# A change to a kernel

A Trainium2 kernel in raw Bass. Each change is traced through the code before it is run; then its result is given, and at the end why.

## The inputs

From the reference program:

~~~python
kernel_name = 'mk_recurrent_d2_jaxref_r4_040c70'
~~~

The reference program's inputs, by name, type and shape:

~~~text
L0_attn_x: float32 [1, 2048, 512]
L0_attn_Wk: float32 [512, 512]
L0_attn_Wv: float32 [512, 512]
L0_attn_Wr: float32 [512, 512]
L0_attn_Wo: float32 [512, 512]
L0_attn_tm_k: float32 [1, 1, 512]
L0_attn_tm_v: float32 [1, 1, 512]
L0_attn_tm_r: float32 [1, 1, 512]
L0_attn_time_decay: float32 [512]
L0_attn_time_first: float32 [512]
L0_attn_ln_g: float32 [512]
L0_attn_ln_b: float32 [512]
L0_ffn_gate_w: float32 [2, 512]
L0_ffn_w_gate: float32 [2, 2048, 512]
L0_ffn_w_up: float32 [2, 2048, 512]
L0_ffn_w_down: float32 [2, 512, 2048]
L1_attn_Wq_sem: float32 [512, 512]
L1_attn_Wk_sem: float32 [512, 128]
L1_attn_Wq_geo: float32 [512, 512]
L1_attn_Wk_geo: float32 [512, 128]
L1_attn_Wv: float32 [512, 256]
L1_attn_Wo: float32 [1024, 512]
L1_attn_logit_scale: float32 [16]
L1_ffn_shared_w1: float32 [2, 512, 352]
L1_ffn_shared_b1: float32 [2, 352]
L1_ffn_shared_w2: float32 [2, 352, 512]
L1_ffn_shared_b2: float32 [2, 512]
L1_ffn_routed_w1: float32 [16, 512, 352]
L1_ffn_routed_b1: float32 [16, 352]
L1_ffn_routed_w2: float32 [16, 352, 512]
L1_ffn_routed_b2: float32 [16, 512]
L1_ffn_centroids: float32 [16, 512]
L1_ffn_bias: float32 [16]
~~~

## The kernel

This version passes the check below. Parts that the changes do not touch are left out, as marked.

~~~python
from contextlib import ExitStack
import concourse.bass as bass
from concourse import mybir
F32 = mybir.dt.float32
F32R = mybir.dt.float32r
ALU = mybir.AluOpType
ACT = mybir.ActivationFunctionType
AX = mybir.AxisListType
P = 128
D = 512
KC = D // P
T = 2048
NT = T // P
TB = 4
BLK = T // TB
TPB = BLK // P
WCOLS = 3072
H, HKV, DV = 16, 4, 64
MBLK, NPOOL, WIN = 64, 28, 256
HI, LO = 0, 1
PASSES = [(HI, HI), (HI, LO), (LO, HI)]
# ... lines 22 to 30 stand in the diff
        return self.ctx.enter_context(self.nc.psum_tensor(f"{self.tag}_ps_{name}", shape, dt))
# ... lines 32 to 40 stand in the diff
    def __call__(self, ins):
# ... lines 42 to 44 left out
def shared_experts_stage(nc, A, router, keep, xnT_dram, rows_dram, base_dram):
    FC, G = 3, 2
# ... lines 47 to 58 stand in the diff
        s_ahead = a.sem("kv_w_loaded")
# ... lines 60 to 67 left out
        s_yadd = a.sem("y_added")
# ... lines 69 to 98 stand in the diff
                for f in range(FC):
                    pool.wait_ge(s_hhi, k * FC + f + 1)
                    nc.gpsimd.tensor_tensor(h[k % 2][LO][:, f, :], h32[f][:], f32(h[k % 2][HI][:, f, :]),
# ... lines 102 to 106 left out
        def _(act):
# ... lines 108 to 113 left out
            for k in range(G * TB):
# ... lines 115 to 117 left out
                for f in range(FC):
                    act.wait_ge(s_hid, k * FC + f + 1)
# ... lines 120 to 125 stand in the diff
                        act.wait_ge(s_y, (k - 1) * TPB)
                    nc.scalar.copy(h[k % 2][HI][:, f, :], h32[f][:]).then_inc(s_hhi, 1)
# ... lines 128 to 130 left out
        def _(dve):
# ... lines 132 to 134 left out
            for k in range(G * TB):
# ... lines 136 to 143 left out
        def _(pe):
            def hidden(k):
                g, tb = k // TB, k % TB
                pe.wait_ge(s_w, g + 1)
                for f in range(FC):
                    if k:
                        pe.wait_ge(s_h32, (k - 1) * FC + f + 1)
# ... lines 151 to 157 left out
            def down(k):
                g = k // TB
                pe.wait_ge(s_h, (k + 1) * FC)
                if k == 0:
                    env.tensor_before_y(pe)
                for tt in range(TPB):
                    if k:
                        pe.wait_ge(s_yadd, (k - 1) * TPB + tt + 1)
                    for f in range(FC):
                        for n, (p, q) in enumerate(PASSES):
                            last = nc.tensor.matmul(yb[tt][:], h[k % 2][p][:, f, tt * P:(tt + 1) * P],
                                                    w[g][q][:, DOWN + f * D:DOWN + (f + 1) * D],
                                                    start=(f == 0 and n == 0), stop=(f == FC - 1 and n == 2))
# ... lines 171 to 179 left out
            for k in range(2, G * TB):
# ... lines 181 to 183 left out
            down(G * TB - 1)
class Stage:
    pass
def logits_tensor(nc, pe, moving, wt, s_wt, yb, lgT, s_lgT, ident, E, ps, s_lg, s_parts=None):
# ... lines 188 to 198 left out
        last = nc.tensor.transpose(ps[:, t, :], lgT[t // TPB][:, t % TPB * P:(t % TPB + 1) * P], ident[0:E, 0:E])
# ... lines 200 to 205 stand in the diff
RG = 16
RW = KC * 2 * P + D
# ... lines 208 to 214 stand in the diff
        consts = a.sb("consts", [P, P + 2 * NT + (2 * RB - 1) * (RP + 1)])
# ... lines 216 to 228 left out
        sel = a.sb("sel", [P, NT])
# ... lines 230 to 252 left out
        s_st = a.sem("stats_step")
# ... lines 254 to 259 left out
        s_out = a.sem("whole_stored")
        s_c = a.sem("chain")
        s_sh = a.sem("shifted")
        s_pre = a.sem("root_table_loaded")
        s_exp = a.sem("exponentials")
        s_cum = a.sem("choices_ready")
# ... lines 266 to 272 stand in the diff
        @block.sync
        def _(sp):
# ... lines 275 to 283 left out
            for b in range(TB):
# ... lines 285 to 287 left out
                sp.dma_start(xT_dram[:, :, cols], whole[:, :, cols]).then_inc(s_out, 16)
            sp.wait_ge(s_wh, NT)
            sp.dma_start(xT_dram[:, :, T - 2 * P:T], tail).then_inc(s_tail, 16)
            sp.wait_ge(s_out, 16 * TB)
# ... lines 292 to 300 left out
        def _(dve):
# ... lines 302 to 305 left out
            def statistics(b):
                if b:
                    dve.wait_ge(s_x[b], 16)
                for t in range(TPB * b, TPB * b + TPB):
                    if b == 0:
                        dve.wait_ge(s_x0[t], 16)
                    nc.vector.bn_stats(stats[:, t, :], y[:, t, :]).then_inc(s_st, 1)
            def aggregate(b):
                for t in range(TPB * b, TPB * b + TPB):
                    dve.wait_ge(s_st, t + 1)
# ... lines 316 to 331 left out
            def choose(b):
                dve.wait_ge(s_dot, TPB * b + TPB)
                link(nc.vector.tensor_scalar(sel[:, tiles(b)], lg[:, tiles(b)], 0.0, None, ALU.is_ge))
                first = TPB * b
                nc.vector.tensor_tensor_scan(cum[:, first + 1:first + TPB + 1], ones[:, 0:TPB], sel[:, tiles(b)],
# ... lines 337 to 393 left out
        def _(act):
# ... lines 395 to 408 left out
            nc.scalar.activation(preset[:], eps[:], ACT.Sqrt).then_inc(s_pre, 1)
# ... lines 410 to 425 left out
        def _(pe):
# ... lines 427 to 433 left out
            def counts(b):
# ... lines 435 to 438 left out
                nc.tensor.matmul(cp, tri, sel[:, tiles(b)], start=True, stop=False)
# ... lines 440 to 457 left out
def routed_ffn_stage(nc, w_dram, xs_dram, ys_dram, ident_dram, keep, xT_dram):
# ... lines 459 to 468 left out
    def tiles(n):
        return RT * (n // NI) + START[n % NI]
# ... lines 471 to 478 stand in the diff
        ident = a.sb("ident", [P, P])
        raw = [a.sb(f"raw{i}", [P, RW]) for i in range(2)]
        w = [[a.sb(f"w{b}{'hl'[s]}", [P, RW], F32R) for s in (HI, LO)] for b in range(RB)]
# ... lines 482 to 484 left out
        hT = [[a.sb(f"hT{i}{'hl'[s]}", [P, QR], F32R) for s in (HI, LO)] for i in range(2)]
# ... lines 486 to 488 left out
        hp = a.ps("h32", [P, QR])
# ... lines 490 to 505 left out
        s_h = a.sem("h_ready")
# ... lines 507 to 514 stand in the diff
            body(0, True, False)
# ... lines 516 to 518 left out
        def walk(i, first, step):
            for j in range(2):
                for u in range(NI):
                    n = NI * j + u
                    entering = list(range(START[u + 1], START[u + 1] + ITEMS[u + 1])) if first and j == 0 and u + 1 < NI else []
# ... lines 524 to 530 left out
        def _(sp):
# ... lines 532 to 546 left out
            def rows_of(dram, t):
                b = BLOCK_OF[t // 2]
                if b == RB - 1:
                    return dram[bass.ds(single_at(), P), :] if dram is xs_dram else dram[t * P:(t + 1) * P, :]
                return dram[bass.ds(row_at(b) + (t - 2 * FIRST_OF[b]) * P, P), :]
            def load_x(t):
                src = rows_of(xs_dram, t)
# ... lines 554 to 566 left out
            sp.wait_ge(keep.scattered, 16 * NT)
# ... lines 568 to 575 left out
            for t in range(8, RT):
# ... lines 577 to 579 left out
            sp.wait_ge(keep.tail_stored, 16)
            sp.wait_ge(s_xt, RT)
# ... lines 582 to 590 stand in the diff
                b = m % RB
# ... lines 592 to 600 left out
        def _(act):
            def fill(i, m, fresh):
                b = m % RB
                act.wait_ge(s_raw[m % 2], 16 * RB * i + 16 * (m // 2 + 1))
                if not fresh:
                    used = FIRST_OF[b] + (RBLOCKS[b] if b < RB - 1 else 1)
                    act.wait_ge(s_y, 2 * RT * i + RT * (m // RB - 1) + min(2 * used, RT))
# ... lines 608 to 616 left out
            def body(i, first, last):
                def step(k, n, j, u, start, entering):
# ... lines 619 to 629 left out
                    if not isinstance(k, int) or k >= 2:
                        act.wait_ge(s_y, 2 * RT * i + tiles(n - 1))
# ... lines 632 to 639 left out
        def _(dve):
# ... lines 641 to 659 left out
            def add(i, n, parts, fresh):
                for tt in parts:
                    g, t = tiles(n) + tt, START[n % NI] + tt
                    dve.wait_ge(s_y, 2 * RT * i + g + 1)
# ... lines 664 to 705 left out
        def _(pe):
# ... lines 707 to 734 left out
            def down(i, k, n, parts):
# ... lines 736 to 738 left out
                for tt in parts:
                    g = tiles(n) + tt
                    if not isinstance(i, int) or 2 * RT * i + g >= 2:
                        pe.wait_ge(s_yadd, 2 * RT * i + g - 1)
# ... lines 743 to 746 left out
            def body(i, first, last):
                def step(k, n, j, u, start, entering):
                    prior = [] if start else list(range(ITEMS[(u - 1) % NI]))
# ... lines 750 to 780 left out
def time_mix_stage(nc, A, keep, xT_dram, ys_dram, x1_dram, rows_dram, xnT_dram):
    TM_K, DECAY, FIRST, LN_G = 0, 3, 4, 5
    K_, V_, R_, O_ = range(4)
# ... lines 784 to 790 stand in the diff
        mix = [a.sb(f"mix{m}", [P, KC, BLK]) for m in range(3)]
# ... lines 792 to 804 left out
        part = [[a.sb(f"part{i}{'hl'[s]}", [P, KC, P], F32R) for s in (HI, LO)] for i in range(2)]
# ... lines 806 to 870 left out
        s_x1s = [a.sem(f"x1_stored{t}") for t in range(TPB)]
# ... lines 872 to 876 left out
        s_ys = [a.sem(f"rows_stored{i}") for i in range(2)]
        s_t = a.sem("rows_turned")
        s_hi = a.sem("hi_ready")
        s_bs = a.sem("block_sums")
# ... lines 881 to 887 stand in the diff
        def need(eng, sem, n):
# ... lines 889 to 894 left out
        def _(sp):
# ... lines 896 to 901 left out
            def store_x1(j):
                sp.wait_ge(s_x1, j + 1)
                sp.dma_start(x1_dram[j * P:(j + 1) * P, :], g[j % TPB][:]).then_inc(s_x1s[j % TPB], 16)
            def store_rows(j):
                sp.wait_ge(s_y, j + 1)
                sp.dma_start(rows_dram[j * P:(j + 1) * P, :], y[j % 2][:]).then_inc(s_ys[j % 2], 16)
            def store_parts(j):
                sp.wait_ge(s_lo, j + 1)
                for s in (HI, LO):
                    sp.dma_start(xnT_dram[s, j, :, :], f32(part[j % 2][s][:]).rearrange("p c n -> p (c n)"))\
# ... lines 912 to 917 stand in the diff
            load_rows(1)
# ... lines 919 to 946 left out
            sp.dma_start(keep.pre[:, 0:WCOLS], A["moe_shared"][0, :, :]).then_inc(s_ahead, 16)
# ... lines 948 to 968 left out
            store_parts(14)
# ... lines 970 to 980 stand in the diff
            def diff(b):
# ... lines 982 to 1007 left out
            def gather(j):
# ... lines 1009 to 1014 stand in the diff
            def add_x(j):
# ... lines 1016 to 1052 left out
        def _(dve):
# ... lines 1054 to 1061 left out
            def blend(m, b):
                sem, done = ((s_mk, s_k), (s_mv, s_v), (s_mr, s_r))[m]
                need(dve, done, KC * b)
                for c in range(KC):
                    if c % 2 == 0:
                        dve.wait_ge(s_d, 2 * b + c // 2 + 1)
                    nc.vector.scalar_tensor_tensor(mix[m][:, c, :], d[c // 2][:, c % 2, :], vec[:, TM_K + m, c:c + 1],
# ... lines 1069 to 1479 left out
def top4_router(nc, A, keep):
    E, TOP = 16, 4
    def router(a, yb):
# ... lines 1483 to 1485 left out
        cen = [a.sb(f"cen{'hl'[s]}", [P, KC, E], F32R) for s in (HI, LO)]
# ... lines 1487 to 1496 left out
        sel = a.sb("sel", [P, NT, E])
# ... lines 1498 to 1559 left out
        def gates(dve):
            nc.vector.tensor_scalar(sel[:], rank[:], float(TOP), None, ALU.is_lt).then_inc(s_sel, 1)
# ... lines 1562 to 1672 left out
        def tensor_step(pe, k):
            if k == 5:
                pe.wait_ge(s_sel, 1)
                nc.tensor.matmul(counts[:, 0].rearrange("p t e -> p (t e)"), tri,
                                 sel[:].rearrange("p t e -> p (t e)"), start=True, stop=True)
                nc.tensor.matmul(counts[:, 1].rearrange("p t e -> p (t e)"), ones[:],
                                 sel[:].rearrange("p t e -> p (t e)"), start=True, stop=True).then_inc(s_cnt, 1)
# ... lines 1680 to 1688 left out
MF = 3
MPLAN = [(2, 1), (2, 0), (2, 1), (1, 1), (2, 1), (1, 1)] * MQ + [(2, 1), (1, 1)] * 3
MKINDS = [k for k, first in MPLAN]
MHEADS = [first for k, first in MPLAN]
MU = len(MPLAN)
MCYC = 12
# ... lines 1695 to 1701 stand in the diff
        w2 = [[a.sb(f"w2_{j}{'hl'[s]}", [P, W2], F32R) for s in (HI, LO)] for j in range(2)]
        b1 = [a.sb(f"b1_{j}", [P, MF]) for j in range(2)]
        x_in = [[a.sb(f"x_in{j}{tt}", [P, D]) for tt in range(2)] for j in range(2)]
        xs = [a.sb(f"xs{'hl'[s]}", [P, KC, MR], F32R) for s in (HI, LO)]
        h = [[a.sb(f"h{j}{'hl'[s]}", [P, MF, MR], F32R) for s in (HI, LO)] for j in range(2)]
# ... lines 1707 to 1735 left out
        s_h = a.sem("h_ready")
# ... lines 1737 to 1743 stand in the diff
            with eng.Fori(1, MU // MCYC - 1) as i:
                for m in range(MCYC):
                    run(i, m)
            for m in range(MCYC):
                run(MU // MCYC - 1, m)
# ... lines 1749 to 1787 left out
        def is_quad(n):
            return MHEADS[n] == 0 or (n + 1 < MU and MHEADS[n + 1] == 0)
# ... lines 1790 to 1805 left out
        def exists(i, m):
            return not isinstance(i, int) or MCYC * i + m < MU
# ... lines 1808 to 1815 left out
        def _(sp):
# ... lines 1817 to 1838 left out
            def store(i, m):
                n = kind(i, m)
                first = tile_no(i, m)
                dst = ys_dram[some(first * P, n * P), :]
                wait(sp, s_yc, tiles_ahead(i, m) + n)
# ... lines 1844 to 1850 stand in the diff
                j, n = m % 2, kind(i, m)
# ... lines 1852 to 1868 left out
        def _(act):
            def raw_loads(i, m):
                return 16 * (ahead(i, m, lambda n: MHEADS[n] * (sum(MHEADS[0:n]) % 2 == side(i, m))) + 1)
            def split1(i, m):
# ... lines 1873 to 1877 left out
                nc.scalar.copy(b1[j][:], raw1[j][:, W1:W1 + MF]).then_inc(s_b1, 1)
# ... lines 1879 to 1885 left out
            def run(i, m):
# ... lines 1887 to 1897 left out
                def relu(f):
# ... lines 1899 to 1901 left out
                    nc.scalar.activation(hb[f][:, 0:n], hb[f][:, 0:n], ACT.Relu, bias=b1[wj][:, f:f + 1]).then_inc(s_h32, 1)
# ... lines 1903 to 1915 left out
        def _(dve):
# ... lines 1917 to 1922 left out
            def copy_y(i, m):
                for tt in range(kind(i, m)):
                    wait(dve, s_y, tiles_ahead(i, m) + tt + 1)
                    if tt == 0:
                        wait(dve, s_out, 16 * number(i, m))
# ... lines 1928 to 1955 left out
        def _(pe):
# ... lines 1957 to 2008 left out
            down(MU // MCYC - 1, MCYC - 1)
# ... lines 2010 to 2013 left out
def kv_tiles(nc, ctx, keep):
    def pair(name, shape):
        return [ctx.enter_context(nc.sbuf_tensor(f"{name}{'hl'[s]}", shape, F32R, side="right")) for s in (HI, LO)]
    keep.kbd = pair("kbd", [P, HKV, 2, 32])
    keep.kwin = pair("kwin", [P, HKV, 2, WIN])
    keep.vbd = pair("vbd", [P, HKV, 2, 2, DV])
    keep.vwin = pair("vwin", [P, 2, HKV, 3, DV])
    keep.kq = pair("kq", [P, 2, HKV, 4, 32])
def raw_tiles(nc, ctx, keep):
    keep.raw_o = ctx.enter_context(nc.sbuf_tensor("raw_o", [P, KC * 2 * D], F32, side="right"))
    keep.raw_q = ctx.enter_context(nc.sbuf_tensor("raw_q", [P, KC, 2 * D], F32, side="right"))
def folded_tiles(nc, ctx, keep):
    keep.vw = ctx.enter_context(nc.sbuf_tensor("folded_v", [P, 2, HKV, D], F32R, side="right"))
    keep.mq = ctx.enter_context(nc.sbuf_tensor("folded_q", [P, 2, KC, D], F32R, side="right"))
# ... lines 2028 to 2048 stand in the diff
        bV = a.ps("vwin", [P, 2, HKV, DV])
# ... lines 2050 to 2053 left out
        hot = keep.raw_o[:, 0:HOT * (P + MG)].rearrange("p (n k) -> p n k", n=HOT)
        slots = keep.raw_o[:, 3328:3328 + P + MG]
        at_row = keep.raw_o[:, 3584:3584 + 4 * NT]
        at_tile = keep.raw_o[:, 3648:3648 + 4 * NT]
# ... lines 2058 to 2089 left out
        s_lsc = a.sem("logit_scale_step")
        s_ksc = a.sem("k_scaled")
# ... lines 2092 to 2098 stand in the diff
        def quarter(h):
            return slice(32 * h, 32 * h + 32)
        @block.sync
        def _(sp):
            sp.dma_start(slots, A["moe_slots"]).then_inc(s_slots, 16)
            for b in range(TB):
# ... lines 2105 to 2107 left out
                if b == 1:
                    sp.wait_ge(s_w, 1)
                    sp.dma_start(sel_raw, A["att_sel"]).then_inc(s_sel_in, 16)
                    sp.dma_start(lscale[:], A["att_lscale"]).then_inc(s_lsc_in, 16)
                    sp.dma_start(keep.raw_q[:].rearrange("p c n -> p (c n)"),
                                 A["att_q"].rearrange("p c n -> p (c n)")).then_inc(s_pre, 16)
# ... lines 2114 to 2119 stand in the diff
                nc.gpsimd.memset(f32(m[:]), 0.0).then_inc(s_zero, 1)
# ... lines 2121 to 2126 left out
        def _(act):
# ... lines 2128 to 2133 stand in the diff
            nc.scalar.activation(lscale[:], lscale[:], ACT.Exp).then_inc(s_lsc, 1)
# ... lines 2135 to 2141 left out
            nc.scalar.copy(kw[HI][:, 0, :], bS[:, 0:WIN]).then_inc(s_khi, 1)
            nc.scalar.copy(kp[HI][:, 0, :], bS[:, WIN:WIN + 32]).then_inc(s_khi, 1)
# ... lines 2144 to 2147 left out
            nc.scalar.copy(kw[HI][:, 1, :], rot[(TB - 1) % 2][:, BLK - WIN:BLK]).then_inc(s_khi, 1)
# ... lines 2149 to 2155 left out
            for j in range(2):
                act.wait_ge(s_pl, j + 2)
                for e in range(2):
                    nc.scalar.copy(kwin[HI][half(e), 2 * j:2 * j + 2, e, :],
                                   bK[j][half(e), :].rearrange("p (g k) -> p g k", k=WIN)).then_inc(s_phi, 1)
        @block.vector
        def _(dve):
            link = Chain(dve, s_c)
            sums = keep.sums
            link(nc.vector.memset(bar[:, :, NPOOL + 1:32], 0.0))
            link(nc.vector.tensor_scalar_mul(bar[:, :, 0:NPOOL], sums[:, :, 0:NPOOL], 1.0 / MBLK))
            link(nc.vector.tensor_reduce(bar[:, :, NPOOL:NPOOL + 1], sums[:, :, NPOOL:2 * NT], AX.X, ALU.add))
            link(nc.vector.tensor_scalar_mul(bar[:, :, NPOOL:NPOOL + 1], bar[:, :, NPOOL:NPOOL + 1], 1.0 / WIN))
# ... lines 2169 to 2192 left out
            nc.vector.tensor_tensor(bars[LO][:], bar[:].unsqueeze(2).to_broadcast([P, KC, 4, 32]), f32(bars[HI][:]),
# ... lines 2194 to 2220 left out
            nc.vector.tensor_tensor(kw[LO][:, 0, :], bS[:, 0:WIN], f32(kw[HI][:, 0, :]), ALU.subtract).then_inc(s_klo, 1)
# ... lines 2222 to 2257 left out
        def _(pe):
# ... lines 2259 to 2289 left out
            project(bS[:, 0:WIN], KS, lambda q, c: xn[q][:, NT - 2:NT, c, :], s_sw)
            pe.wait_ge(s_b, 1)
            project(bS[:, WIN:WIN + 32], KS, lambda q, c: bars[q][:, c, 0, :], s_sp)
            geo_block(2)
            values(bP[:].rearrange("p g d -> p (g d)"), lambda p, c: bars[p][:, c].rearrange("p h k -> p (h k)"), s_vp)
# ... lines 2295 to 2298 left out
            for g in range(HKV):
                for r in range(2):
                    for e in range(2):
                        for s in (HI, LO):
                            nc.tensor.matmul(bL[:, r, g, :], sel[:, e, g, :], kp[s][:, r, :],
                                             start=(e == 0 and s == HI), stop=(e == 1 and s == LO))
            for g in range(HKV):
                for r in range(2):
                    for s in (HI, LO):
                        last = nc.tensor.matmul(bL[:, 2, g, :], sel[:, r, g, :], kp[s][:, r, :],
# ... lines 2309 to 2311 left out
            for g in range(HKV):
                for r in range(2):
                    for s in (HI, LO):
                        last = nc.tensor.matmul(bK[g // 2][:, g % 2 * WIN:(g % 2 + 1) * WIN], sel[:, r, g, :],
                                                kw[s][:, r, :], start=(r == 0 and s == HI), stop=(r == 1 and s == LO))
                if g % 2:
                    last.then_inc(s_pl, 1)
# ... lines 2319 to 2325 stand in the diff
        wqs_pw = a.sb("wqs_pw", [P, 2, 2048], F32R)
        wqT_pw = a.sb("wqT_pw", [P, 2, 2048], F32R)
        wo = [a.sb(f"wo{'hl'[s]}", [P, PAIRS, D], F32R) for s in (HI, LO)]
        qT = [a.sb(f"qT{'hl'[s]}", [P, PAIRS, 2 * P], F32R) for s in (HI, LO)]
# ... lines 2330 to 2336 stand in the diff
        wmask = a.sb("wmask", [P, 3 * P], F32R)
# ... lines 2338 to 2341 left out
        negm = [a.sb(f"negm{i}", [P, 4]) for i in range(2)]
# ... lines 2343 to 2348 stand in the diff
        sb_ = a.ps("scores", [P, D])
# ... lines 2350 to 2355 left out
        sw = [wide[:, i, :].rearrange("p (h k) -> p h k", k=WIN) for i in range(2)]
# ... lines 2357 to 2408 left out
        s_olo = a.sem("oT_lo_ready")
# ... lines 2410 to 2416 stand in the diff
        def _(sp):
# ... lines 2418 to 2424 left out
            sp.dma_start(wmask_raw, A["att_wmask"]).then_inc(s_const, 16)
# ... lines 2426 to 2432 stand in the diff
                pool.wait_ge(s_wohi, k + 1)
                nc.gpsimd.tensor_tensor(wo[LO][:, 2 * k:2 * k + 2, :].rearrange("p a n -> p (a n)"),
                                        raw_o[:, 1024 * k:1024 * (k + 1)],
                                        f32(wo[HI][:, 2 * k:2 * k + 2, :]).rearrange("p a n -> p (a n)"),
                                        ALU.subtract).then_inc(s_wo, 1)
            for u in range(2 * HKV):
                pool.wait_ge(s_inv, u + 1)
                nc.gpsimd.tensor_tensor(sw[u % 2][:, 2:4, :], sw[u % 2][:, 2:4, :],
                                        winv[u % 2][:, 2:4].unsqueeze(2).to_broadcast([P, 2, WIN]), ALU.mult)\
                  .then_inc(s_pb, 1)
        @block.scalar
        def _(act):
# ... lines 2445 to 2452 left out
            act.wait_ge(s_scale, 1)
            nc.scalar.mul(scale[:], scale[:], float(32.0 ** -0.5)).then_inc(s_scale, 1)
            nc.scalar.copy(ident_r[:], ident[:]).then_inc(s_cast, 1)
            nc.scalar.copy(wmask[:], wmask_raw).then_inc(s_cast, 1)
            for k in range(4):
                nc.scalar.copy(wo[HI][:, 2 * k:2 * k + 2, :].rearrange("p a n -> p (a n)"),
                               raw_o[:, 1024 * k:1024 * (k + 1)]).then_inc(s_wohi, 1)
            for j in range(2):
# ... lines 2461 to 2478 left out
            def exps(u):
# ... lines 2480 to 2482 left out
                for h in range(4):
                    nc.scalar.activation(sw[u % 2][:, h, :], qb[u % 2][:, h // 2, h % 2 * WIN:(h % 2 + 1) * WIN], ACT.Exp,
# ... lines 2485 to 2640 left out
        def _(pe):
# ... lines 2642 to 2700 left out
            def scores(u):
# ... lines 2702 to 2708 left out
                for c in range(2):
                    nc.tensor.matmul(qb[u % 2][:, c, :].rearrange("p (h k) -> p h k", k=WIN), ident_r[:],
                                     wmask[:, (1 - i) * P:(3 - i) * P].unsqueeze(1).to_broadcast([P, 2, WIN]),
# ... lines 2712 to 2766 left out
def attention_stage(nc, A, keep, xnT_dram, base_dram, ys_dram, x1_dram, last_dram, out_dram):
# ... lines 2768 to 2774 stand in the diff
        madd_raw = a.sb("madd_raw", [P, NT, 32])
# ... lines 2776 to 2781 left out
        tt = a.sb("tt", [P, 2, D])
        qT = [a.sb(f"qT{'hl'[s]}", [P, HKV, P], F32R) for s in (HI, LO)]
# ... lines 2784 to 2786 left out
        pT = [a.sb(f"pT{'hl'[s]}", [P, HKV, P], F32R) for s in (HI, LO)]
# ... lines 2788 to 2822 left out
        s_base = [a.sem(f"base_loaded{i}") for i in range(2)]
# ... lines 2824 to 2826 left out
        s_gate = a.sem("gate_ready")
# ... lines 2828 to 2834 stand in the diff
                if i >= NX:
# ... lines 2836 to 2839 left out
            def load_rows(k):
# ... lines 2841 to 2843 left out
                sp.dma_start(z[k % 2][:], base_dram[m * P:(m + 1) * P, :]).then_inc(s_base[k % 2], 16)
# ... lines 2845 to 2847 left out
            def store(k):
                m = ORDER[k]
                sp.wait_ge(s_res, k + 1)
                sp.dma_start(out_dram[m * P:(m + 1) * P, :], res[k % 2][:]).then_inc(s_st[k % 2], 16)
# ... lines 2852 to 2867 left out
            for i in range(2):
# ... lines 2869 to 2874 stand in the diff
                    if k >= 2:
                        pool.wait_ge(s_z, TOP * (k - 2) + s + 1)
                    nc.gpsimd.indirect_dma_start(
                        out=rows[k % 2][s][:], out_offset=None, in_=ys_dram,
# ... lines 2879 to 2924 left out
        def _(dve):
# ... lines 2926 to 2954 left out
            def mix(k):
                dve.wait_ge(s_base[k % 2], 16 * (k // 2 + 1))
# ... lines 2957 to 2965 left out
            def final(k):
# ... lines 2967 to 2970 left out
                else:
                    dve.wait_ge(s_o, k - 1)
                    dve.wait_ge(s_st[k % 2], 16 * (k // 2))
# ... lines 2974 to 3079 left out
def program(nc, A, out):
    with ExitStack() as ctx:
        def scratch(name, shape=(T, D)):
            return nc.dram_tensor(name, shape, F32, kind="Internal").ap()
# ... lines 3084 to 3089 stand in the diff
        keep.row4 = ctx.enter_context(nc.sbuf_tensor("row4", [P, 4, NT], F32))
        keep.idx = ctx.enter_context(nc.sbuf_tensor("token_list", [P, MG], mybir.dt.uint32))
        keep.gate4 = ctx.enter_context(nc.sbuf_tensor("gate4", [P, 4, NT], F32))
        keep.ids = ctx.enter_context(nc.sbuf_tensor("ids", [P, NT], F32))
        keep.expert = ctx.enter_context(nc.sbuf_tensor("expert", [P, MW], mybir.dt.int32))
        xs, ys = scratch("xs"), scratch("ys", (RT * P, D))
        keep.sums = ctx.enter_context(nc.sbuf_tensor("xn_sums", [P, KC, 2 * NT], F32))
        cp = ExitStack()
        keep.pre = cp.enter_context(nc.sbuf_tensor("ahead", [P, PRE], F32))
        with ExitStack() as c0:
            keep.pos = c0.enter_context(nc.sbuf_tensor("pos", [P, NT], mybir.dt.uint32))
            keep.top = c0.enter_context(nc.sbuf_tensor("top", [P, NT], F32))
            keep.table = c0.enter_context(nc.sbuf_tensor("table", [P, 2 * RB], mybir.dt.int32))
            keep.place = c0.enter_context(nc.sbuf_tensor("place", [P, NT], mybir.dt.uint32))
            keep.spot = c0.enter_context(nc.sbuf_tensor("spot", [P, NT], F32))
            keep.second = c0.enter_context(nc.sbuf_tensor("second", [P, NT], F32))
            keep.paired = c0.enter_context(nc.sbuf_tensor("paired", [P, 1], F32))
            keep.turnback = c0.enter_context(nc.sbuf_tensor("turnback", [P, 1], F32))
            c_rows = c0.enter_context(ExitStack())
            keep.rows = c_rows.enter_context(nc.sbuf_tensor("rows0", [P, RT, D], F32))
            keep.y = keep.rows[:, 0:NT, :]
            keep.scattered = nc.alloc_semaphore("front_rows_scattered")
            keep.tail_stored = nc.alloc_semaphore("front_tail_stored")
# ... lines 3113 to 3117 left out
        with ExitStack() as c:
            with ExitStack() as c2:
                keep.xn = parts(c2, "xn1", [P, NT, KC, P])
                with ExitStack() as c3:
                    keep.y = c3.enter_context(nc.sbuf_tensor("y1", [P, NT, D], F32))
# ... lines 3123 to 3128 left out
            folded_tiles(nc, c, keep)
# ... lines 3130 to 3135 stand in the diff
    from concourse.bass_utils import run_bass_kernel_spmd as run
    nc = bacc.Bacc("TRN2", target_bir_lowering=False, num_devices=1)
    arrays, A = {}, {}
# ... lines 3139 to 3141 left out
        A[name] = nc.dram_tensor("in_" + name, a.shape, mybir.dt.from_np(a.dtype), kind="ExternalInput").ap()
# ... lines 3143 to 3155 left out
    for n in range(RP + 1):
        left, first, second = n, 0, n
        for size in RBLOCKS:
            mine = left >= size
            expert_of.append(0 if mine else 1)
            row_of.append(2 * P * (first if mine else second))
# ... lines 3162 to 3174 left out
    FH = 384
    w1 = np.concatenate([inp["L1_ffn_shared_w1"], inp["L1_ffn_routed_w1"]])
    w2 = np.concatenate([inp["L1_ffn_shared_w2"], inp["L1_ffn_routed_w2"]])
    b1 = np.concatenate([inp["L1_ffn_shared_b1"], inp["L1_ffn_routed_b1"]])
    b2 = np.concatenate([inp["L1_ffn_shared_b2"], inp["L1_ffn_routed_b2"]])
    G, F = b1.shape
    w1 = np.pad(w1, ((0, 0), (0, 0), (0, FH - F))).reshape(G, KC, P, FH).transpose(0, 2, 1, 3).reshape(G, P, KC * FH)
    w2 = np.concatenate([w2, b2[:, None, :], np.zeros((G, FH - F - 1, D), w2.dtype)], axis=1)
    b1 = np.concatenate([b1, np.ones((G, 1), b1.dtype), np.zeros((G, FH - F - 1), b1.dtype)], axis=1)
    w2 = w2.reshape(G, 3, P, D).transpose(0, 2, 1, 3).reshape(G, P, 3 * D)
    b1 = b1.reshape(G, 3, P).transpose(0, 2, 1)
    give("moe_shared", np.concatenate([w1, w2], axis=2)[0:2])
    give("moe_b1", b1[0:2].transpose(1, 2, 0))
    give("moe_w1", np.concatenate([w1, b1], axis=2)[2:])
# ... lines 3189 to 3213 left out
    S = np.concatenate([-sin, sin] * HKV)
    give("att_krope", np.stack([C, S], axis=1).reshape(P, 2, TB, BLK).transpose(2, 0, 1, 3))
    give("att_qrope", np.stack([cos, -sin, sin]).reshape(3, 16, NT, P).transpose(3, 2, 0, 1))
    sel = np.zeros((P, 2, HKV, P), f4)
# ... lines 3218 to 3234 left out
~~~

## The check

Each version is built for the chip and then run in the instruction-level simulator with its race detector on. The run must end, and the outputs must be finite and agree with the reference within bounds. A version can fail by a data race, a semaphore race, a deadlock, NaN or inf, wrong values, a read of memory that it has not written, or a refusal by the build. The simulator fills memory that was never written with NaN and refuses most reads of bytes that still belong to an earlier tile.

## Change 1, to the kernel above

~~~diff
--- before.py
+++ after.py
@@ -22,9 +22,9 @@
 def f32(ap):
     return ap.bitcast(F32)
 class Pools:
-    def __init__(self, nc, ctx, tag):
-        self.nc, self.ctx, self.tag, self.sems = nc, ctx, tag, []
-        ctx.callback(self.give_back)
+    def __init__(self, nc, ctx, tag, keep):
+        self.nc, self.ctx, self.tag, self.keep, self.sems = nc, ctx, tag, keep, []
+        ctx.callback(self.leave)
     def sb(self, name, shape, dt=F32):
         return self.ctx.enter_context(self.nc.sbuf_tensor(f"{self.tag}_{name}", shape, dt))
     def ps(self, name, shape, dt=F32):
@@ -32,9 +32,18 @@
     def sem(self, name):
         self.sems.append(self.nc.alloc_semaphore(f"{self.tag}_{name}"))
         return self.sems[-1]
-    def give_back(self):
-        self.nc.clear_and_free_semaphores(self.sems)
-        self.nc.all_engine_barrier()
+    def block(self):
+        if self.keep.done:
+            self.nc.clear_and_free_semaphores(self.keep.done)
+        return self.ctx.enter_context(self.nc.Block())
+    def pass_on(self, *sems):
+        self.sems = [s for s in self.sems if s not in sems]
+        self.keep.landing = list(sems)
+    def take(self):
+        self.sems = self.sems + self.keep.landing
+        return self.keep.landing
+    def leave(self):
+        self.keep.done = self.sems
 class Chain:
     def __init__(self, eng, sem, base=0):
         self.eng, self.sem, self.n = eng, sem, base
@@ -47,12 +56,13 @@
     HID = FC * P
     DOWN = KC * HID
     with ExitStack() as ctx:
-        a = Pools(nc, ctx, "shared")
+        a = Pools(nc, ctx, "shared", keep)
         raw = keep.pre[:, 0:WCOLS]
-        w = [[a.sb(f"w{j}{'hl'[s]}", [P, WCOLS], F32R) for s in (HI, LO)] for j in range(G)]
-        h = [[a.sb(f"h{j}{'hl'[s]}", [P, FC, BLK], F32R) for s in (HI, LO)] for j in range(2)]
-        h32 = [a.sb(f"h32_{f}", [P, BLK]) for f in range(FC)]
-        b1 = a.sb("b1", [P, FC, G])
+        def weights(j):
+            return [a.sb(f"w{j}{'hl'[s]}", [P, WCOLS], F32R) for s in (HI, LO)]
+        def hidden_parts(j):
+            return [a.sb(f"h{j}{'hl'[s]}", [P, FC, BLK], F32R) for s in (HI, LO)]
+        w, h = [weights(0)], []
         hb = [a.ps(f"hid{b}", [P, BLK]) for b in range(FC)]
         yb = [a.ps(f"y{b}", [P, D]) for b in range(TPB)]
         s_raw = a.sem("raw_loaded")
@@ -69,30 +79,46 @@
         s_parts = [a.sem(f"xn_parts_loaded{b}") for b in range(TB)]
         s_rows = a.sem("rows_loaded")
         s_base = a.sem("base_stored")
+        s_late = a.sem("last_base_stored")
+        landing = a.take()
+        x1_stored, rows_stored, parts_stored = landing[0:TPB], landing[TPB:TPB + 2], landing[TPB + 2:TPB + 4]
         env = router(a, yb)
-        block = ctx.enter_context(nc.Block())
+        b1 = a.sb("b1", [P, FC, G])
+        h32 = [a.sb(f"h32_{f}", [P, BLK]) for f in range(FC)]
+        h.append(hidden_parts(0))
+        h.append(hidden_parts(1))
+        w.append(weights(1))
+        block = a.block()
         xn, y = keep.xn, keep.y
         @block.sync
         def _(sp):
             env.sync(sp, 0)
             for b in range(TB):
                 tiles = slice(TPB * b, TPB * b + TPB)
+                for i in range(2):
+                    sp.wait_ge(parts_stored[i], 32 * (TPB * b + TPB) // 2)
                 for s in (HI, LO):
                     sp.dma_start(f32(xn[s][:, tiles]).rearrange("p t c n -> p t (c n)"),
                                  xnT_dram[s, tiles, :, :].rearrange("t p n -> p t n")).then_inc(s_parts[b], 16)
                 if b == 0:
                     env.sync(sp, 1)
                     sp.dma_start(b1[:], A["moe_b1"]).then_inc(s_b1, 16)
+            for i in range(2):
+                sp.wait_ge(rows_stored[i], 16 * NT // 2)
             sp.dma_start(y[:], rows_dram.rearrange("(t p) d -> p t d", p=P)).then_inc(s_rows, 16)
+            for t in range(TPB):
+                sp.wait_ge(x1_stored[t], 16 * TB)
             sp.wait_ge(s_w, 1)
             sp.dma_start(raw, A["moe_shared"][1, :, :]).then_inc(s_raw, 16)
             sp.wait_ge(s_w, 2)
             sp.dma_start(keep.pre[:, 0:KC * KVW], A["att_kv"].rearrange("p c n -> p (c n)")).then_inc(s_ahead, 16)
             for t in range(NT):
                 sp.wait_ge(s_yadd, (G - 1) * NT + t + 1)
-                sp.dma_start(base_dram[t * P:(t + 1) * P, :], y[:, t, :]).then_inc(s_base, 16)
-            sp.wait_ge(s_base, 16 * NT)
+                sp.dma_start(base_dram[t * P:(t + 1) * P, :], y[:, t, :])\
+                  .then_inc(s_base if t < NT - TPB else s_late, 16)
+            sp.wait_ge(s_base, 16 * (NT - TPB))
             sp.wait_ge(s_ahead, 16)
+            a.pass_on(s_late)
         @block.gpsimd
         def _(pool):
             for k in range(G * TB):
@@ -120,6 +146,12 @@
                     if k:
                         act.wait_ge(s_h, (k - 1) * FC + f + 1)
                     nc.scalar.activation(h32[f][:], hb[f][:], ACT.Relu, bias=b1[:, f, g:g + 1]).then_inc(s_h32, 1)
+                if k == 1:
+                    for t in range(TPB):
+                        act.wait_ge(x1_stored[t], 16 * TB)
+                    for i in range(2):
+                        act.wait_ge(rows_stored[i], 16 * NT // 2)
+                        act.wait_ge(parts_stored[i], 32 * NT // 2)
                 for f in range(FC):
                     act.wait_ge(s_h32, k * FC + f + 1)
                     if f == 0 and k >= 2:
@@ -200,6 +232,7 @@
     last.then_inc(s_lg, 1)
 RT = NT + 1
 RP = NT // 2
+LATE = 4
 RU = RP + 1
 RBLOCKS = (4, 2, 1, 1)
 RB = len(RBLOCKS) + 1
@@ -208,7 +241,7 @@
 def front_stage(nc, A, keep, xT_dram, xs_dram):
     E = 2
     with ExitStack() as ctx:
-        a = Pools(nc, ctx, "front")
+        a = Pools(nc, ctx, "front", keep)
         ident = a.sb("ident", [P, P])
         gates = a.sb("gates", [1, E, D])
         gdiff = a.sb("gate_diff", [1, D])
@@ -266,7 +299,7 @@
         s_cnt = a.sem("counted")
         s_pos = a.sem("places_ready")
         s_scat, s_tail = keep.scattered, keep.tail_stored
-        block = ctx.enter_context(nc.Block())
+        block = a.block()
         y = keep.y
         def tiles(b):
             return slice(TPB * b, TPB * b + TPB)
@@ -471,8 +504,9 @@
     def sums(n):
         return (2 * NI - 1) * (n // NI) + 2 * (n % NI)
     with ExitStack() as ctx:
-        a = Pools(nc, ctx, "rffn")
-        a.sems += [keep.scattered, keep.tail_stored]
+        a = Pools(nc, ctx, "rffn", keep)
+        keep.landing = [keep.scattered, keep.tail_stored]
+        a.take()
         x_in = [keep.pre[:, i * D:(i + 1) * D] for i in range(4)]
         xs = [a.sb(f"xs{'hl'[s]}", [P, KC, RT * P], F32R) for s in (HI, LO)]
         y = keep.rows
@@ -507,8 +541,9 @@
         s_y = a.sem("y_summed")
         s_yadd = a.sem("y_added")
         s_out = a.sem("y_stored")
+        s_late = a.sem("last_y_stored")
         s_ahead = a.sem("mix_x_loaded")
-        block = ctx.enter_context(nc.Block())
+        block = a.block()
         def bank_of(t):
             return enter_banks[t] if t < ITEMS[0] else turned[:]
         def pairs(eng, body):
@@ -582,9 +617,10 @@
             sp.dma_start(mix_x(keep)[:, :, 1:BLK + 1], xT_dram[:, :, 0:BLK]).then_inc(s_ahead, 16)
             for t in range(RT):
                 sp.wait_ge(s_yadd, RT * (RG - 1) + t + 1)
-                sp.dma_start(rows_of(ys_dram, t), y[:, t, :]).then_inc(s_out, 16)
-            sp.wait_ge(s_out, 16 * RT)
+                sp.dma_start(rows_of(ys_dram, t), y[:, t, :]).then_inc(s_out if t < RT - LATE else s_late, 16)
+            sp.wait_ge(s_out, 16 * (RT - LATE))
             sp.wait_ge(s_ahead, 16)
+            a.pass_on(s_late)
         @block.gpsimd
         def _(pool):
             def fill(i, m, *_):
@@ -784,7 +820,7 @@
     PP, AA, BB = range(3)
     STEPS = KC * TB
     with ExitStack() as ctx:
-        a = Pools(nc, ctx, "mix")
+        a = Pools(nc, ctx, "mix", keep)
         x = mix_x(keep)
         d = [keep.pre[:, KC * (BLK + 1):PRE].rearrange("p (c n) -> p c n", c=2), a.sb("d", [P, 2, BLK])[:]]
         w = [a.sb(f"w{m}", [P, KC, D]) for m in range(4)]
@@ -881,7 +917,8 @@
         s_lo = a.sem("lo_ready")
         s_ps = [a.sem(f"parts_stored{i}") for i in range(2)]
         s_ahead = a.sem("shared_w_loaded")
-        block = ctx.enter_context(nc.Block())
+        ffn_stored, = a.take()
+        block = a.block()
         LAST = TPB * (TB - 2)
         def turned(j):
             return tx if j < LAST else (kp[0], vp[0], kp[1], vp[1])[j % 4]
@@ -912,6 +949,8 @@
                       .then_inc(s_ps[j % 2], 16)
             sp.dma_start(vec[:], A["mix_vec"]).then_inc(s_vec, 16)
             for m in range(4):
+                if m == 2:
+                    sp.wait_ge(ffn_stored, 16 * LATE)
                 sp.dma_start(w[m][:], A["mix_w"][m, :, :, :]).then_inc(s_w[m], 16)
             sp.dma_start(ident[:], A["ident"]).then_inc(s_id, 16)
             load_rows(0)
@@ -970,11 +1009,7 @@
             store_rows(15)
             store_parts(15)
             sp.wait_ge(s_ahead, 16)
-            for t in range(TPB):
-                sp.wait_ge(s_x1s[t], 16 * TB)
-            for i in range(2):
-                sp.wait_ge(s_ys[i], 16 * NT // 2)
-                sp.wait_ge(s_ps[i], 32 * NT // 2)
+            a.pass_on(*s_x1s, *s_ys, *s_ps)
         @block.gpsimd
         def _(pool):
             pool.wait_ge(s_set, 5)
@@ -1009,6 +1044,8 @@
                 t = j % TPB
                 need(pool, s_y, j - TPB + 1)
                 need(pool, s_x1s[t], 16 * (j // TPB))
+                if j == 0:
+                    pool.wait_ge(ffn_stored, 16 * LATE)
                 nc.gpsimd.indirect_dma_start(
                     out=g[t][:], out_offset=None, in_=ys_dram,
                     in_offset=bass.IndirectOffsetOnAxis(ap=keep.pos[:, j:j + 1], axis=0)).then_inc(s_g[t], 16)
@@ -1695,7 +1732,7 @@
 def routed_experts_stage(nc, A, xn_dram, ys_dram, keep):
     W1, W2 = KC * MF * P, MF * D
     with ExitStack() as ctx:
-        a = Pools(nc, ctx, "moe")
+        a = Pools(nc, ctx, "moe", keep)
         raw1 = [a.sb(f"raw1_{j}", [P, W1 + MF]) for j in range(2)]
         raw2 = [a.sb(f"raw2_{j}", [P, W2]) for j in range(2)]
         w1 = [[a.sb(f"w1_{j}{'hl'[s]}", [P, W1], F32R) for s in (HI, LO)] for j in range(2)]
@@ -1737,7 +1774,8 @@
         s_y = a.sem("y_summed")
         s_yc = a.sem("y_copied")
         s_out = a.sem("y_stored")
-        block = ctx.enter_context(nc.Block())
+        last_stored, = a.take()
+        block = a.block()
         def units(eng, run):
             for m in range(MCYC):
                 run(0, m)
@@ -1844,7 +1882,8 @@
                 sp.dma_start(dst.rearrange("(t p) d -> p t d", p=P), y[:, 0:n]).then_inc(s_out, 16)
             units(sp, run)
             store(MU // MCYC - 1, MCYC - 1)
-            sp.wait_ge(s_out, 16 * MU)
+            sp.wait_ge(last_stored, 32)
+            a.pass_on(s_out)
         @block.gpsimd
         def _(pool):
             def gather(i, m):
@@ -2028,21 +2067,21 @@
     keep.wqg = [ctx.enter_context(nc.sbuf_tensor(f"wq_geo{'hl'[s]}", [P, KC, D], F32R, side="right")) for s in (HI, LO)]
 def keys_values_stage(nc, A, keep):
     with ExitStack() as ctx:
-        a = Pools(nc, ctx, "kv")
+        a = Pools(nc, ctx, "kv", keep)
         xn = keep.xn
         raw = keep.pre[:, 0:KC * KVW].rearrange("p (c n) -> p c n", c=KC)
         w = [a.sb(f"w{'hl'[s]}", [P, KC, KVW], F32R) for s in (HI, LO)]
+        bars = [a.sb(f"bar{'hl'[s]}", [P, KC, 4, 32], F32R) for s in (HI, LO)]
+        sel = a.sb("sel", [P, 2, HKV, P], F32R)
+        kw = [a.sb(f"kw{'hl'[s]}", [P, 2, WIN], F32R) for s in (HI, LO)]
         rope = [a.sb(f"rope{i}", [P, 2, BLK]) for i in range(2)]
         t1 = [keep.pre[:, KC * KVW:KC * KVW + BLK], a.sb("t1_1", [P, BLK])]
         t2 = [a.sb(f"t2_{i}", [P, BLK]) for i in range(2)]
         rot = [a.sb(f"rot{i}", [P, BLK]) for i in range(2)]
         bar = a.sb("bar", [P, KC, 32])
-        bars = [a.sb(f"bar{'hl'[s]}", [P, KC, 4, 32], F32R) for s in (HI, LO)]
         geo = a.sb("geo", [P, 32])
         kp = [a.sb(f"kp{'hl'[s]}", [P, 2, 32], F32R) for s in (HI, LO)]
-        kw = [a.sb(f"kw{'hl'[s]}", [P, 2, WIN], F32R) for s in (HI, LO)]
         sel_raw = keep.pre[:, 0:2 * HKV * P].rearrange("p (r g n) -> p r g n", r=2, g=HKV)
-        sel = a.sb("sel", [P, 2, HKV, P], F32R)
         bK = [a.ps(f"k{i}", [P, BLK]) for i in range(2)]
         bX = [a.ps(f"kx{i}", [P, BLK]) for i in range(2)]
         bS = a.ps("sem", [P, WIN + 32])
@@ -2092,7 +2131,8 @@
         s_kqhi = a.sem("kq_hi_ready")
         s_kqlo = a.sem("kq_lo_ready")
         s_pre = a.sem("window_weights_loaded")
-        block = ctx.enter_context(nc.Block())
+        base_stored, = a.take()
+        block = a.block()
         kbd, kwin, vbd, vwin, kq = keep.kbd, keep.kwin, keep.vbd, keep.vwin, keep.kq
         def half(e):
             return slice(64 * e, 64 * e + 64)
@@ -2114,6 +2154,7 @@
             sp.wait_ge(s_list, 4 * NT)
             sp.dma_start(keep.raw_o[:], A["att_o"].rearrange("p c n -> p (c n)")).then_inc(s_pre, 16)
             sp.wait_ge(s_pre, 32)
+            sp.wait_ge(base_stored, 16 * TPB)
         @block.gpsimd
         def _(pool):
             for m in (*kbd, *kwin, *vbd, *vwin, *kq):
@@ -2128,6 +2169,7 @@
             nc.scalar.copy(w[HI][:], raw).then_inc(s_whi, 1)
             act.wait_ge(s_c, 5)
             nc.scalar.copy(bars[HI][:], bar[:].unsqueeze(2).to_broadcast([P, KC, 4, 32])).then_inc(s_bhi, 1)
+            act.wait_ge(base_stored, 16 * TPB)
             act.wait_ge(s_sel_in, 16)
             nc.scalar.copy(sel[:], sel_raw).then_inc(s_sel, 1)
             act.wait_ge(s_lsc_in, 16)
@@ -2319,7 +2361,7 @@
 def window_stage(nc, A, keep, xnT_dram, last_dram):
     PAIRS, W0 = 8, NT - 2
     with ExitStack() as ctx:
-        a = Pools(nc, ctx, "win")
+        a = Pools(nc, ctx, "win", keep)
         kbd, kwin, vbd, vwin, kq = keep.kbd, keep.kwin, keep.vbd, keep.vwin, keep.kq
         wqg, vw, mq = keep.wqg, keep.vw, keep.mq
         raw_o, raw_q = keep.raw_o, keep.raw_q
@@ -2330,7 +2372,6 @@
         xw = [a.sb(f"xw{'hl'[s]}", [P, 2, KC, P], F32R) for s in (HI, LO)]
         pTw = [[a.sb(f"pTw{i}{'hl'[s]}", [P, 2 * P], F32R) for s in (HI, LO)] for i in range(2)]
         wide = a.sb("wide", [P, 2, 1024])
-        tt = a.sb("tt", [P, 2, D])
         pp = [a.sb(f"pp{i}", [P, 4, 32]) for i in range(2)]
         scale = a.sb("scale", [P, D])
         rope = a.sb("rope", [P, 2, 3, 16])
@@ -2343,6 +2384,7 @@
         ssum = a.sb("ssum", [P, 4])
         psum = a.sb("psum", [P, 4])
         winv = [a.sb(f"winv{i}", [P, 4]) for i in range(2)]
+        tt = a.sb("tt", [P, 2, D])
         qb = [a.ps(f"q{i}", [P, 2, D]) for i in range(2)]
         xb = [a.ps(f"x{i}", [P, 4, P]) for i in range(2)]
         tb = a.ps("turned", [P, D])
@@ -2410,7 +2452,7 @@
         s_o = a.sem("out_summed")
         s_res = a.sem("out_copied")
         s_st = a.sem("stored")
-        block = ctx.enter_context(nc.Block())
+        block = a.block()
         def half(e):
             return slice(e * P, (e + 1) * P)
         @block.sync
@@ -2426,7 +2468,7 @@
             for i in range(2):
                 sp.wait_ge(s_res, i + 1)
                 sp.dma_start(last_dram[i * P:(i + 1) * P, :], res[i]).then_inc(s_st, 16)
-            sp.wait_ge(s_st, 32)
+            a.pass_on(s_st)
         @block.gpsimd
         def _(pool):
             for k in range(4):
@@ -2768,7 +2810,7 @@
     NR, TOP, NX = NT - 2, 4, 3
     ORDER = [NT - 2, NT - 1] + list(range(NR))
     with ExitStack() as ctx:
-        a = Pools(nc, ctx, "att")
+        a = Pools(nc, ctx, "att", keep)
         wqg, vw, mq, kq = keep.wqg, keep.vw, keep.mq, keep.kq
         xq = [[a.sb(f"xq{i}{'hl'[s]}", [P, KC, P], F32R) for s in (HI, LO)] for i in range(NX)]
         rope = a.sb("rope", [P, NT, 3, 16])
@@ -2828,7 +2870,8 @@
         s_fin = a.sem("gated")
         s_res = a.sem("result")
         s_st = [a.sem(f"stored{i}") for i in range(2)]
-        block = ctx.enter_context(nc.Block())
+        experts_stored, = a.take()
+        block = a.block()
         @block.sync
         def _(sp):
             def load_x(i):
@@ -2869,6 +2912,7 @@
                 sp.wait_ge(s_st[i], 16 * NT // 2)
         @block.gpsimd
         def _(pool):
+            pool.wait_ge(experts_stored, 16 * MU)
             def gather(k):
                 m = ORDER[k]
                 for s in range(TOP):
@@ -3084,6 +3128,7 @@
         x1, xT = scratch("x1"), scratch("xT", (P, KC, T))
         xnT, base, xn_rows = scratch("xnT", (2, NT, P, KC * P)), scratch("base"), scratch("xn_rows")
         keep = Keep()
+        keep.done = []
         def parts(c, tag, shape):
             return [c.enter_context(nc.sbuf_tensor(f"{tag}{'hl'[s]}", shape, F32R)) for s in (HI, LO)]
         keep.pos4 = ctx.enter_context(nc.sbuf_tensor("pos4", [P, 4, NT], mybir.dt.uint32))
@@ -3130,6 +3175,8 @@
             window_stage(nc, A, keep, xnT, last)
             routed_experts_stage(nc, A, xn_rows, ys1, keep)
             attention_stage(nc, A, keep, xnT, base, ys1, x1, last, out)
+        nc.clear_and_free_semaphores(keep.done)
+        nc.all_engine_barrier()
 def kernel(**inp):
     import numpy as np
     import concourse.bacc as bacc
~~~

### Trace

1. Hunks in order.
 - `Pools` takes `keep`; `block()` clears the previous stage's semaphores; `pass_on`/`take` hand over some; `leave` only records.
 - Shared: `b1`, `h32`, `h`, `w[1]` are allocated after the router. It takes eight semaphores, adds waits on sync and scalar, and puts the last four base stores on `s_late`.
 - `LATE = 4`. Front uses `a.block()`.
 - Routed FFN: takes two semaphores; the last four y stores go on `s_late`.
 - Mix: waits on `ffn_stored` before `w[2]` and before gather 0. Its final waits are removed and eight semaphores passed on.
 - Experts: takes `last_stored`, passes on `s_out`.
 - Keys/values: `bars`, `sel`, `kw` move forward; waits on `base_stored`.
 - Window: `tt` moves last, `s_st` is passed on. Attention: waits for `experts_stored`.
 - Program: `keep.done = []`, and a final clear plus barrier.

2. Python order. The `leave` callback is registered first in the `ExitStack`, so it runs last, after the Block has exited. `pass_on` inside the sync body has run by then, so `self.keep.done = self.sems` excludes the passed semaphores. They join the next user through `take`.

3. Chain of landings.
 - FFN: `[scattered, tail_stored]` taken, `[s_late]` left.
 - Mix unpacks one and leaves 4+2+2 = 8. Shared slices 0:4, 4:6, 6:8 in that same order, and leaves one.
 - Keys/values unpacks one and passes none. Window does not take, and overwrites with `[s_st]`.
 - Experts unpacks one and leaves `[s_out]`; attention unpacks one.
 All lengths agree.

4. Can a clear meet a live wait or a new owner? A stage's semaphores are allocated before its `block()` frees the former stage's, so the two sets differ. The freed numbers can be given out only to the following stage, past another Block end. The old code also cleared right after the Block with only a later barrier, so the Block's own end has to hold the engines together. What `nc.Block()` or the clear does internally is not printed; this stays a residual doubt. Two stages' semaphores now coexist under the 256 on the core, of which some are reserved; the total cannot be formed.

5. Are all increments finished before each clear?
 - `ffn_stored`: four DMAs, 64, waited for as `16 * LATE`.
 - `x1_stored`: 4 each, `16 * TB` = 64. Rows: 8 each, 128. Parts: 8 tiles of two DMAs, 256, and the sync loop at b=3 waits for 32*16//2 = 256.
 - `base_stored`: four DMAs, 64 = `16 * TPB`.
 - `last_stored`: two DMAs, 32. `experts_stored`: `16 * MU`, the former final count.
 Every handed semaphore is waited to its full value in the stage that takes it.

6. Intermediate parts waits. At b=0 the threshold is 64, covering j=0,2 or j=1,3. The Trainium skill's DMA page warns that two in-flight DMAs sharing one semaphore can meet a wait early. All parts stores were issued before this stage. `part[j % 2]` has two buffers, and the line that makes its writer wait for `s_ps` is left out; the counter per parity is evidently kept for that reuse. If so, only j=14 and 15 can be open, and thresholds 64, 128 and 192 are already covered.

7. FFN late stores: t = 13..16 read `y[:, t, :]`, `rows0` bytes 26624 to 34816. With `rows0` released, mix allocates from its base: `d` 0–4096, `w[0]` to 12288, `w[1]` to 20480, `w[2]` to 28672, `w[3]` to 36864. Only `w[2]` and `w[3]` touch the late rows, and `if m == 2: sp.wait_ge(ffn_stored, 16 * LATE)` precedes both loads. Tiles 0..12 are covered by `16 * (RT - LATE)` = 208, on a semaphore only they increment. If `rows0` is not released there is no overlap. The DRAM reader, the indirect gather, waits at j=0 on the same queue.

8. Shared over mix's open stores. Sources are `g`, `y`, `part`. Their addresses cannot be formed, since many mix buffers are left out. Shared places `xn1` (64 KiB) and `y1` (32 KiB) low, then `w[0]` (24 KiB), the router, `b1`, `h32`, `h[0]`, `h[1]`, `w[1]`. Which writes precede full waits? `xn`, `w[0]`, router, `h32`, `h[0]`. `h[1]` follows the scalar waits at k=1, and its LO half follows `s_hhi`. `w[1]` comes from the raw reload, which sync issues after the x1, rows and parts waits. The design needs the mix sources to lie high, under `h[1]` and `w[1]`. Mix's printed head alone (`d`, `w`, `mix`) ends at 60 KiB and its stores come from later buffers, which is compatible. This remains the least provable place.

9. DRAM reads in shared. `xnT_dram` tiles follow both parts semaphores. `rows_dram` follows both rows waits. `x1_dram` is read in attention, after the x1 waits and Block ends. Closed.

10. Keys/values over base stores. `y1` tiles 12..15 lie at 24576 to 32768 from its base. What is KVW? `d[0]` needs PRE = 2052 + 1024 = 3076, and `t1[0]` needs 4*KVW + 512 to fit, so KVW is at most 641. With 640, `w` takes 2*10240 = 20480, `bars` ends at 24576, `sel` at 28672, `kw` at 32768, and `rope` begins exactly after. The definition is not printed, but the new order fits 640 to the byte. `sel` is written by scalar after `act.wait_ge(base_stored, 16 * TPB)`; `kw[HI]` is later in the same stream. `kw[LO]` subtracts `kw[HI]`, hence must follow it. `bars[HI]` precedes the wait but is below 24576.

11. Experts over window's `res` stores. The definition of `res` is left out; moving `tt` last suggests it is a view of `tt`. Bytes before `tt`: 32768 + 32768 + 16384 + 8192 + 4096 + 8192 + 1024 + 2048 + 384 + 1536 + 96 = 107488, plus four unseen lines. Experts, taking `MR` as 256: 12312 + 12288 + 24576 + 24576 + 24 + 8192 + 8192 + 12288 = 102448; a `y` of 4096 gives 106544, and an identity of 512 gives 107056. That ends below `tt`, provided both start at the same base and nothing larger is unseen. `last_dram` is read in attention, after `sp.wait_ge(last_stored, 32)` and the Block end.

12. Attention over experts' last y store. That source sits near 102 KiB, if allocated after `h`. Attention's printed buffers (`xq` 12 KiB, `rope` 3, `madd_raw` 2, `tt`, `qT`, `pT` 4 each) and its row sets (16) reach far less. Its gathers follow the pool wait, which also covers `ys_dram`.

13. Hang? Each new wait names increments of an already issued DMA from the previous stage. None depends on the waiting engine, so no cycle arises.

14. Weighing. No certain fault is found. The printed addresses land on the chosen guards closely (w[2], KVW 640, `tt` last). The riskiest access is shared's early writes over mix's open sources, closed only as far as `act.wait_ge(x1_stored[t], 16 * TB)` before `h[1]`. The forecast is a pass, with a data race there as the chief alternative.

Verdict before the run: it passes the check (chance of passing: 74 in 100).

### Result

The version passed the check.

## Why change 1 passed

A near version failed with a data race:

~~~text
RaceCondition: Single-core race (core 0)
WRITE(mix_d) without proper synchronization with prior op READ(rows0) that updates rffn_y_stored to 16, but this WRITE only waited on rffn_y_stored >= 0. The prior op is SDMA packets on HWDGE queue of SP (qSPDynamicHW) engines 0,1,2,3,4,5,6,7,8,9,10,11,12,13,14,15 (#114 on engine 0).
[cut]
~~~

From that version to this one (the hunks that bear on the fault; 13 others are left out):

~~~diff
--- before.py
+++ after.py
@@ -218,4 +233,5 @@
 RT = NT + 1
 RP = NT // 2
+LATE = 4
 RU = RP + 1
 RBLOCKS = (4, 2, 1, 1)
@@ -526,4 +542,5 @@
         s_yadd = a.sem("y_added")
         s_out = a.sem("y_stored")
+        s_late = a.sem("last_y_stored")
         s_ahead = a.sem("mix_x_loaded")
         block = a.block()
@@ -601,7 +618,8 @@
             for t in range(RT):
                 sp.wait_ge(s_yadd, RT * (RG - 1) + t + 1)
-                sp.dma_start(rows_of(ys_dram, t), y[:, t, :]).then_inc(s_out, 16)
+                sp.dma_start(rows_of(ys_dram, t), y[:, t, :]).then_inc(s_out if t < RT - LATE else s_late, 16)
+            sp.wait_ge(s_out, 16 * (RT - LATE))
             sp.wait_ge(s_ahead, 16)
-            a.pass_on(s_out)
+            a.pass_on(s_late)
         @block.gpsimd
         def _(pool):
@@ -932,4 +950,6 @@
             sp.dma_start(vec[:], A["mix_vec"]).then_inc(s_vec, 16)
             for m in range(4):
+                if m == 2:
+                    sp.wait_ge(ffn_stored, 16 * LATE)
                 sp.dma_start(w[m][:], A["mix_w"][m, :, :, :]).then_inc(s_w[m], 16)
             sp.dma_start(ident[:], A["ident"]).then_inc(s_id, 16)
@@ -1026,5 +1046,5 @@
                 need(pool, s_x1s[t], 16 * (j // TPB))
                 if j == 0:
-                    pool.wait_ge(ffn_stored, 16 * RT)
+                    pool.wait_ge(ffn_stored, 16 * LATE)
                 nc.gpsimd.indirect_dma_start(
                     out=g[t][:], out_offset=None, in_=ys_dram,
~~~

The weak place is memory handed on while old stores still read it. `rows0` gives its bytes to mix buffers, and its store DMAs were no longer all awaited.

The near version did `a.pass_on(s_out)` for all 17 stores, and the printed waits on them in the next stage stood at gather 0. Its message names READ(rows0), the op that brings `rffn_y_stored` to 16 (the t = 0 store), against WRITE(mix_d), which waited for >= 0. The engine of that write is not named; `diff`, on the Pool queue, is likely.

Here `sp.wait_ge(s_out, 16 * (RT - LATE))` finishes tiles 0 to 12 (208) inside the old stage. Only tiles 13 to 16 ride on `s_late`. If both start at the same base, these are bytes 26624 to 34816: above `mix_d` (0 to 4096) and inside `w[2]` and `w[3]`, whose loads follow `sp.wait_ge(ffn_stored, 16 * LATE)`.

The rule comes from the message and the Trainium skill's DMA page: only the full completion count shows that a DMA has finished. The kernel before the change waited `16 * RT` before leaving the stage. Each change between the versions alone: not run.

On a chip. No chip run of this version is shown, and a pass in the simulator leaves that open.

The trace in hindsight. Step 7 decided it: 208 awaited, 64 for the rest before `w[2]`; its byte ranges recount correctly.

Step 8 is false where it lists the writes before the full waits as "`xn`, `w[0]`, router, `h32`, `h[0]`". `y` and `b1` belong there too: the `y` load stands before the `x1_stored` waits on sync, and the `b1` load before the last parts waits.

Steps 4, 6, 8, 10, 11 and 12 rest on left-out lines or guesses: the Block's end, the `s_ps` guard, mix's addresses, KVW 640, `MR` 256 and `res`. The pass shows no reported conflict at those places in the simulator; it does not confirm the guessed values. Step 7's open question whether `rows0` is released is settled by the message: `mix_d` overlaps it.

To carry over. When a stage's last stores are left in flight past its end, map each unfinished source's bytes onto the next stage's buffers, and check that the first write to each overlapping buffer follows a wait for those stores' full count.
